# Re-ordering the phase-one SBUF allocations that the expert phase overlays, with a matching wait on the scalar engine

A Trainium2 kernel in raw Bass, reviewed for correctness before it was run.

## The reference

~~~python
import numpy as np
import jax
import jax.numpy as jnp
def _softmax(x, axis=-1):
    return jax.nn.softmax(x, axis=axis)
def _gelu(x):
    return jax.nn.gelu(x, approximate=True)
def _silu(x):
    return jax.nn.silu(x)
def _sigmoid(x):
    return jax.nn.sigmoid(x)
def _layernorm(x, axis=-1, eps=1e-05):
    m = jnp.mean(x, axis=axis, keepdims=True)
    v = jnp.var(x, axis=axis, keepdims=True)
    return (x - m) / jnp.sqrt(v + eps)
def _scatter_add(tgt, idx, src, axis=0):
    return tgt.at[idx].add(src)
def _segment_sum(src, seg, n):
    return jax.ops.segment_sum(src, seg, n)
kernel_name = 'mk_seq_postln_d1_jaxref_r4_9dc92a'
def setup_inputs(seed: int=0):
    np.random.seed(seed)
    _w = jnp.asarray
    def _L0_attn_setup():
        import jax, jax.numpy as jnp
        import numpy as np
        D_MODEL = 256
        D_STATE = 64
        EXPAND = 2
        D_INNER = D_MODEL * EXPAND
        DT_RANK = 32
        B, L = (4, 1024)
        key = jax.random.key(seed)
        ks = jax.random.split(key, 8)
        s = lambda fan_in: 1.0 / np.sqrt(fan_in)
        return {'x': jax.random.normal(ks[0], (B, L, D_MODEL), dtype=jnp.float32), 'W_in': jax.random.uniform(ks[1], (2 * D_INNER, D_MODEL), minval=-s(D_MODEL), maxval=s(D_MODEL)), 'conv_w': jax.random.uniform(ks[2], (D_INNER, 1, 4), minval=-s(4), maxval=s(4)), 'conv_b': jax.random.uniform(ks[3], (D_INNER,), minval=-s(4), maxval=s(4)), 'W_x': jax.random.uniform(ks[4], (DT_RANK + 2 * D_STATE, D_INNER), minval=-s(D_INNER), maxval=s(D_INNER)), 'W_dt': jax.random.uniform(ks[5], (D_INNER, DT_RANK), minval=-s(DT_RANK), maxval=s(DT_RANK)), 'b_dt': jax.random.uniform(ks[6], (D_INNER,), minval=-s(DT_RANK), maxval=s(DT_RANK)), 'W_out': jax.random.uniform(ks[7], (D_MODEL, D_INNER), minval=-s(D_INNER), maxval=s(D_INNER))}
    _L0_attn_in = _L0_attn_setup()
    def _L0_ffn_setup():
        import jax, jax.numpy as jnp
        import numpy as np
        E = 16
        K = 4
        NG = 4
        TG = 2
        SCALE = 2.5
        NORM_TOPK = True
        H = 256
        I = 128
        SH_I = I * 2
        B, S = (2, 512)
        key = jax.random.key(seed)
        ks = jax.random.split(key, 9)
        def w(k, shape, fan_in):
            return jax.random.normal(k, shape, jnp.float32) * (1.0 / np.sqrt(fan_in))
        return {'hidden_states': jax.random.normal(ks[0], (B, S, H), jnp.float32), 'gate_w': w(ks[1], (E, H), H), 'gate_bias': jnp.zeros((E,), jnp.float32), 'Wg': w(ks[2], (E, I, H), H), 'Wu': w(ks[3], (E, I, H), H), 'Wd': w(ks[4], (E, H, I), I), 'Ws_g': w(ks[5], (SH_I, H), H), 'Ws_u': w(ks[6], (SH_I, H), H), 'Ws_d': w(ks[7], (H, SH_I), SH_I)}
    _L0_ffn_in = _L0_ffn_setup()
    _d = {'L0_attn_x': _L0_attn_in['x'], 'L0_attn_W_in': _L0_attn_in['W_in'], 'L0_attn_conv_w': _L0_attn_in['conv_w'], 'L0_attn_conv_b': _L0_attn_in['conv_b'], 'L0_attn_W_x': _L0_attn_in['W_x'], 'L0_attn_W_dt': _L0_attn_in['W_dt'], 'L0_attn_b_dt': _L0_attn_in['b_dt'], 'L0_attn_W_out': _L0_attn_in['W_out'], 'L0_ffn_gate_w': _L0_ffn_in['gate_w'], 'L0_ffn_gate_bias': _L0_ffn_in['gate_bias'], 'L0_ffn_Wg': _L0_ffn_in['Wg'], 'L0_ffn_Wu': _L0_ffn_in['Wu'], 'L0_ffn_Wd': _L0_ffn_in['Wd'], 'L0_ffn_Ws_g': _L0_ffn_in['Ws_g'], 'L0_ffn_Ws_u': _L0_ffn_in['Ws_u'], 'L0_ffn_Ws_d': _L0_ffn_in['Ws_d']}
    _x0 = _d['L0_attn_x']
    _d['L0_attn_x'] = jax.random.normal(jax.random.fold_in(jax.random.key(seed), 1), (2, 2048, 256), dtype=_x0.dtype)
    del _x0
    return _d
def reference(L0_attn_x, L0_attn_W_in, L0_attn_conv_w, L0_attn_conv_b, L0_attn_W_x, L0_attn_W_dt, L0_attn_b_dt, L0_attn_W_out, L0_ffn_gate_w, L0_ffn_gate_bias, L0_ffn_Wg, L0_ffn_Wu, L0_ffn_Wd, L0_ffn_Ws_g, L0_ffn_Ws_u, L0_ffn_Ws_d):
    def _L0_attn_ref(x, W_in, conv_w, conv_b, W_x, W_dt, b_dt, W_out):
        import jax, jax.numpy as jnp
        import numpy as np
        D_MODEL = 256
        D_STATE = 64
        EXPAND = 2
        D_INNER = D_MODEL * EXPAND
        DT_RANK = 32
        B, L = (4, 1024)
        Bsz, Lseq, _ = x.shape
        d_inner = W_in.shape[0] // 2
        shortcut = x
        xz = jnp.einsum('bld,ed->ble', x, W_in)
        xs, z = (xz[..., :d_inner], xz[..., d_inner:])
        xc = jax.lax.conv_general_dilated(xs.transpose(0, 2, 1), conv_w, (1,), [(3, 0)], dimension_numbers=('NCH', 'OIH', 'NCH'), feature_group_count=d_inner)
        xc = jax.nn.silu(xc + conv_b[None, :, None]).transpose(0, 2, 1)
        xp = jnp.einsum('ble,fe->blf', xc, W_x)
        dt = xp[..., :DT_RANK]
        a = jax.nn.softplus(jnp.einsum('blr,er->ble', dt, W_dt) + b_dt)
        y = xc * a
        out = jnp.einsum('ble,de->bld', y * jax.nn.silu(z), W_out)
        return out + shortcut
    def _L0_ffn_ref(hidden_states, gate_w, gate_bias, Wg, Wu, Wd, Ws_g, Ws_u, Ws_d):
        import jax, jax.numpy as jnp
        import numpy as np
        E = 16
        K = 4
        NG = 4
        TG = 2
        SCALE = 2.5
        NORM_TOPK = True
        H = 256
        I = 128
        SH_I = I * 2
        B, S = (2, 512)
        x = hidden_states
        b, s, h = x.shape
        n = b * s
        xf = x.reshape(n, h)
        logits = xf @ gate_w.T
        scores = jax.nn.sigmoid(logits)
        sfc = scores + gate_bias
        epg = E // NG
        grp = sfc.reshape(n, NG, epg)
        g_scores = jax.lax.top_k(grp, 2)[0].sum(-1)
        _, gidx = jax.lax.top_k(g_scores, TG)
        gmask = jax.nn.one_hot(gidx, NG, dtype=sfc.dtype).sum(1)
        emask = jnp.repeat(gmask, epg, axis=1)
        masked = jnp.where(emask > 0, sfc, -jnp.inf)
        _, topk_idx = jax.lax.top_k(masked, K)
        topk_w = jnp.take_along_axis(scores, topk_idx, axis=1)
        if K > 1 and NORM_TOPK:
            topk_w = topk_w / (topk_w.sum(-1, keepdims=True) + 1e-20)
        topk_w = topk_w * SCALE
        cw = (jax.nn.one_hot(topk_idx, E, dtype=topk_w.dtype) * topk_w[..., None]).sum(1)
        hg = jnp.einsum('nh,eih->nei', xf, Wg)
        hu = jnp.einsum('nh,eih->nei', xf, Wu)
        act = jax.nn.silu(hg) * hu
        y = jnp.einsum('nei,ne,ehi->nh', act, cw, Wd)
        shared = jax.nn.silu(xf @ Ws_g.T) * (xf @ Ws_u.T) @ Ws_d.T
        y = y + shared
        return (x + y.reshape(b, s, h)).astype(hidden_states.dtype)
    x = L0_attn_x
    x = _layernorm(x + _L0_attn_ref(x, L0_attn_W_in, L0_attn_conv_w, L0_attn_conv_b, L0_attn_W_x, L0_attn_W_dt, L0_attn_b_dt, L0_attn_W_out), axis=-1)
    x = _layernorm(x + _L0_ffn_ref(x, L0_ffn_gate_w, L0_ffn_gate_bias, L0_ffn_Wg, L0_ffn_Wu, L0_ffn_Wd, L0_ffn_Ws_g, L0_ffn_Ws_u, L0_ffn_Ws_d), axis=-1)
    return x
_drawn_inputs = setup_inputs
def setup_inputs(seed=0):
    import zlib
    import numpy as np
    out = dict(_drawn_inputs(seed))
    spreads = {'L0_ffn_gate_bias': (0.0, 0.1)}
    factors = {'L0_attn_W_x': 6.592, 'L0_attn_W_dt': 6.322, 'L0_attn_b_dt': 5.03}
    for name, (base, spread) in spreads.items():
        noise = np.random.default_rng([zlib.crc32(name.encode()), seed]).standard_normal(out[name].shape)
        drawn = base * np.exp(spread * noise) if base else spread * noise
        out[name] = jnp.asarray(drawn.astype(out[name].dtype))
    for name, factor in factors.items():
        out[name] = (out[name] * factor).astype(out[name].dtype)
    return out
~~~

## The kernel before

This version read memory that it had not written, or went out of bounds:

~~~text
RuntimeError: Attempt to read data for sbuf tensor sel (id: 78) accessed memory that's potentially conflicting with
  - ew_d_hi (line 48, 
~~~

Parts that the change does not touch are left out, as marked.

~~~python
import concourse.bass as bass
from concourse import mybir
from contextlib import ExitStack
P = 128
F32 = mybir.dt.float32
F32R = mybir.dt.float32r
BF16 = mybir.dt.bfloat16
I32 = mybir.dt.int32
ALU = mybir.AluOpType
ACT = mybir.ActivationFunctionType
AX_X = mybir.AxisListType.X
EPS = 1e-5
SCALE = 2.5
TOP = 4
GROUPS_KEPT = 2
CAP_STEP = 2e38
RSQRT_MAGIC = float(0x5F3759DF)
NEWTON = 3
EXP_MAX = 2.0 ** 60
def mamba_moe(nc, x_tok, x_T, w_in_T, conv_w, conv_b, w_x_T, w_dt_T, b_dt, w_out_T,
              gate_w_T, gate_bias, wg_T, wu_T, wd_T, ws_g_T, ws_u_T, ws_d_T, out, seq_len):
    N, D = x_tok.shape
    DI = w_in_T.shape[1] // 2
    R = w_dt_T.shape[0]
    TAPS = conv_w.shape[2]
    E, _, I = wg_T.shape
    SH = ws_d_T.shape[0]
    T = 512
    NT = N // T
    SUB = T // P
    KD, KI, KS = D // P, DI // P, SH // P
    NG = 4
    EG = E // NG
    ROW = D + 2 * E
    HALVES = 2
    HT = NT // HALVES
    CAP = N // HALVES + P
    IDLE = E * CAP
    HALF = IDLE + P
    RING = 4
    HTILES = -(-(N // HALVES * TOP // P + E) // (SUB * RING)) * SUB * RING
    NTILES = HALVES * HTILES
    HALO = TAPS - 1
    x_buf = nc.dram_tensor("x_buf", (HALVES * HALF, ROW), F32).ap()
    y_buf = nc.dram_tensor("y_buf", (TOP * N, D), F32).ap()
    with ExitStack() as ctx:
        def sb(name, shape, dt=F32, scope=ctx):
            return scope.enter_context(nc.sbuf_tensor(name, shape, dt))
        def sem(name):
            return ctx.enter_context(nc.semaphore(name))
        psum = ctx.enter_context(nc.psum_tensor("psum", [P, 8, T], F32))
        res = sb("res", [P, N // P, D])
        ident = sb("ident", [P, P])
        counts = sb("counts", [P, NT + HALVES, E])
        pad_row = sb("pad_row", [P, ROW])
        region = sb("region", [P, E])
        ntile_i = sb("ntile_i", [P, E], I32)
        row_step = sb("row_step", [P, E])
        ends = [sb(f"ends{i}", [P, 8 + E]) for i in range(3)]
        tile_no = sb("tile_no", [P, 1])
        ntile, is_past, past_step = (ends[i][:, 8:8 + E] for i in (2, 0, 1))
        tile_ef, tile_row = sb("tile_ef", [P, 1]), sb("tile_row", [P, 1])
        tile_e = sb("tile_e", [1, NTILES], I32)
        tile_at = sb("tile_at", [1, NTILES], I32)
        pad_at = sb("pad_at", [1, HALVES * E], I32)
        row = [sb(f"row{i}", [P, SUB, ROW]) for i in range(2)]
        row_id = [sb(f"row_id{i}", [P, SUB, TOP], I32) for i in range(2)]
        NORMED = N // HALVES // P
        o_stats = row[0][:, 0, 0:6 * NORMED].rearrange("p (b s) -> p b s", s=6)
        o_mv = row[0][:, 0, 6 * NORMED:8 * NORMED].rearrange("p (b s) -> p b s", s=2)
        o_var, o_neg_half, o_newton, o_half_bits = (row[0][:, 0, i * NORMED:(i + 1) * NORMED] for i in range(8, 12))
        o_half_bits = o_half_bits.bitcast(I32)
        o_rstd, o_shift = ([row[0][:, 1, i * NORMED:(i + 1) * NORMED] for i in v] for v in ((0, 1), (2, 3)))
        assert 12 * NORMED <= ROW
        p0 = ExitStack()
        raw_gu = sb("raw_gu", [P, E, KD, 2 * I], F32, p0)
        raw_d = sb("raw_d", [P, E, D], F32, p0)
        p1sb = lambda name, shape, dt=F32: sb(name, shape, dt, p0)
        win_hi, win_lo = (p1sb(n, [P, KD, 2 * DI], F32R) for n in ("win_hi", "win_lo"))
        xT = p1sb("xT", [P, KD, T])
        x_hi, x_lo = (p1sb(n, [P, KD, T], F32R) for n in ("x_hi", "x_lo"))
        xc = p1sb("xc", [P, KI, T])
        zs = p1sb("zs", [P, KI, T])
        m = p1sb("m", [P, KI, T])
        sp = p1sb("sp", [P, KI, T])
        KDT = 3 * R + 2
        wx = p1sb("wx", [P, KI, 3 * R])
        wdt = p1sb("wdt", [KDT, DI], F32R)
        wout = p1sb("wout", [P, KI, D])
        dt = p1sb("dt", [KDT, T], F32R)
        halo_x = p1sb("halo_x", [P, KI, HALO])
        halo_kept = p1sb("halo_kept", [P, KI, HALO])
        halo_3, halo_2, halo_1 = (p1sb(f"halo_{n}", [P, KI, n]) for n in (3, 2, 1))
        xtok = p1sb("xtok", [P, SUB, D])
        row.append(p1sb("row2", [P, SUB, ROW]))
        row_id.append(p1sb("row_id2", [P, SUB, TOP], I32))
        ROWS = len(row)
        x1T_hi, x1T_lo = (p1sb(n, [P, KD, T], F32R) for n in ("x1T_hi", "x1T_lo"))
        gw = p1sb("gw", [P, KD, E])
        gw_split = p1sb("gw_split", [P, KD, 2 * E], F32R)
        gw_hi, gw_lo = (gw_split[:, :, i * E:(i + 1) * E] for i in range(2))
        cw_taps = p1sb("cw_taps", [P, KI, TAPS])
        cbias = p1sb("cbias", [P, KI])
        wsd = p1sb("wsd", [P, KS, D])
        gbias = p1sb("gbias", [P, E])
        keep = p1sb("keep", [P, NT])
        tri = p1sb("tri", [P, P], BF16)
        ones = p1sb("ones", [P, P], BF16)
        before = p1sb("before", [P, NG, NG])
        tok_row = p1sb("tok_row", [P, SUB])
        sg = p1sb("sg", [P, KS, T])
        sh = p1sb("sh", [P, KS, T])
        stats = p1sb("stats", [P, SUB, 6])
        mv = p1sb("mv", [P, SUB, 2])
        var, neg_half, rstd, newton, shift = (p1sb(n, [P, SUB]) for n in ("var", "neg_half", "rstd", "newton", "shift"))
        half_bits = p1sb("half_bits", [P, SUB], I32)
        S3 = [P, SUB, E]
        score, sfc, picked = p1sb("score", S3), p1sb("sfc", S3), p1sb("picked", S3)
        above, equal, posn = (p1sb(n, S3) for n in ("above", "equal", "posn"))
        wsel, slots = equal, picked
        sel = p1sb("sel", S3, BF16)
        pair_max, pair_sum = p1sb("pair_max", [P, SUB * NG, 2]), p1sb("pair_sum", [P, SUB * NG, 2])
        g1, g2, gsc = (p1sb(n, [P, SUB * NG]) for n in ("g1", "g2", "gsc"))
        cmp_a, cmp_b = (v[:, :, :].rearrange("p b (g k) -> p b g k", k=NG) for v in (above, posn))
        assert E == NG * NG
        gcap = p1sb("gcap", [P, SUB * NG])
        top8 = p1sb("top8", [P, SUB, 8])
        pos8 = top8
        nabove, wsum = p1sb("nabove", [P, SUB]), p1sb("wsum", [P, SUB])
        ones_f = p1sb("ones_f", S3)
        block_start = p1sb("block_start", S3)
        wsgu_hi, wsgu_lo = (p1sb(n, [P, KD, 2 * SH], F32R) for n in ("wsgu_hi", "wsgu_lo"))
        p0.close()
        p2 = ctx.enter_context(ExitStack())
        p2sb = lambda name, shape, dt=F32: sb(name, shape, dt, p2)
        t_hi, t_lo = ([p2sb(f"{n}{i}", [P, KD, T], F32R) for i in range(2)] for n in ("t_hi", "t_lo"))
        g_act = p2sb("g_act", [P, SUB, I])
        e_act = p2sb("e_act", [P, SUB, I])
        a_hi, a_lo = p2sb("a_hi", [P, T], F32R), p2sb("a_lo", [P, T], F32R)
        y_out = [p2sb(f"y_out{i}", [P, SUB, D]) for i in range(2)]
        assert 4 * KD * T + 2 * SUB * I + 2 * T + 2 * SUB * D == E * KD * 2 * I
        ew_d_lo = p2sb("ew_d_lo", [P, E, D], F32R)
        ew_gu_hi, ew_gu_lo = (p2sb(n, [P, E, KD, 2 * I], F32R) for n in ("ew_gu_hi", "ew_gu_lo"))
        y_id = [p2sb(f"y_id{i}", [P, SUB], I32) for i in range(RING)]
        tiles_in = p2sb("tiles_in", [P, RING, SUB, ROW])
        y_in = [p2sb(f"y_in{i}", [P, TOP, D]) for i in range(SUB)]
        ew_d_hi = p2sb("ew_d_hi", [P, E, D], F32R)
        p2.close()
        p3 = ctx.enter_context(ExitStack())
        y_in += [sb(f"y_in{i}", [P, TOP, D], F32, p3) for i in range(SUB, 2 * SUB)]
        win_f = sp[:, :, :].rearrange("p a b -> p (a b)").rearrange("p (k n) -> p k n", k=KD)
        wsgu_f = sh[:, :, :]
        wdt_f = sg[0:KDT, 0, :]
        names = """w_in_in w_x_in w_dt_in w_out_in gate_in w_sgu_in w_sd_in consts_in
            win_h win_l wdt_h wdt_l wdt_step gw_h gw_l wsgu_h wsgu_l
            ones_ready keep_one keep_ready pre_zero id_zero id_ready tri_one tri_ready before_one before_ready const_ready
            xT_in xtok_in x_hi_done x_lo_done x_mm z_mm x_evac z_evac halo_in halo_step halo_done conv_step halo_added
            xc_done m_done
            wx_mm dt_hi dt_lo dt_ones wdt_mm abs_done exp_done ln_done sp_done y_done
            wout_mm ln_in bn bn_mv norm_step norm_ready x1_done xt_mm x1T_h x1T_l
            gate_mm gate_sum gate_exp route_step sel_done rank_mm routed sent0 sent1 sent2
            sgu_mm ssilu h_done sd_mm res_done
            raw_in table_step table_mm table_done pad_at_done pad_ready pads_out ew_hi ew_gu_low ew_d_low
            tile_in0 tile_in1 tile_in2 tile_in3 t_mm t_h t_l gu_mm g_silu e_mul at_mm a_h a_l y_mm
            y_evac y_id_done y_sent0_0 y_sent0_1 y_sent1_0 y_sent1_1
            y_in0 y_in1 y_in2 y_in3 y_in4 y_in5 y_in6 y_in7 y_paired
            y_used0 y_used1 y_used2 y_used3 y_used4 y_used5 y_used6 y_used7 y_paired_dve y_summed
            o_bn o_agg o_norm o_ready o_done stored""".split()
        s = {n: sem(n) for n in names}
        def at_least_alone(eng, name, n):
            if isinstance(n, int):
                return at_least(eng, name, n)
            n = eng.to_reg(n)
            eng.wait_ge(s["ones_ready"], 1)
            eng.wait_ge(s[name], n)
        def at_least(eng, name, n):
            if isinstance(n, int) and n <= 0:
                return
            eng.wait_ge(s[name], n)
        TABLE_STEPS = 16
        def table_bank(h, i):
            at = (3 * SUB + 1) * E + i * HTILES
            return psum[0:1, (3, 5)[h], at:at + HTILES]
        NORM_STEPS = 4 + 3 * NEWTON
        NQ = NTILES // SUB
        def quad(j, u):
            return RING * j + u, u % RING, j + u // RING, u % 2
        def table_values(eng, table, q, most):
            return nc.values_load_multi_w_load_instructions(
                table[0:1, bass.ds(SUB * q, SUB)], engines=(eng.engine,), min_val=0, max_val=most,
                skip_runtime_bounds_check_because="the table is clamped to these bounds")[1]
        def quads_left(j):
            return RING if isinstance(j, int) and j == NB - 1 else 2 * RING
        def is_first(j, u):
            return isinstance(j, int) and j == 0 and u == 0
        HQ, HB = HTILES // SUB, HTILES // SUB // RING
        NB = HALVES * HB
        HG = HT
        assert HB > HG
        def half_of(j, u):
            return ((j if isinstance(j, int) else j.min_val) * RING + u) // HQ
        def group_of(j):
            return j - (NB - HG)
        def each_quad(eng, iteration):
            def body(j):
                for u in range(RING):
                    iteration(j, u)
            body(0)
            with eng.Fori(1, HB) as j:
                body(j)
            for j in range(HB, NB - HG + 1):
                body(j)
            with eng.Fori(NB - HG + 1, NB - 1) as j:
                body(j)
            body(NB - 1)
        def sums_beside(j):
            return (j if isinstance(j, int) else j.min_val) >= NB - HG
        LAG = 2
        def block_beside(j, u):
            first = isinstance(j, int) and j == NB - HG
            if not sums_beside(j) or first and u < LAG:
                return []
            return [(group_of(j) - (u < LAG), (u - LAG) % SUB)]
        blocks_behind = [(HG - 1, i) for i in range(SUB - LAG, SUB)]
        def y_left(eng, j, u):
            q, slot, turn, par = quad(j, u)
            if isinstance(q, int) and q < 0:
                return
            h = half_of(j, u)
            at_least(eng, f"y_sent{par}_{h}", 16 * SUB * (RING // 2 * (turn - h * HB) + slot // 2 + 1))
        def results_sent(eng, h):
            for par in range(2):
                at_least(eng, f"y_sent{par}_{h}", 16 * SUB * HQ // 2)
        def norm_blocks(k):
            return (0, SUB * HG) if k == 0 else (SUB * (HG + k - 1), SUB)
        def slots_of(g):
            n = g - HG
            return [((i + SUB) if n % 2 == 0 else i, n // 2 + 1 if n % 2 == 0 else HG + n // 2 + 1) for i in range(SUB)]
        def sum_of(g, i):
            return psum[:, 2 * (g - HG) + i // 2, (i % 2) * D:(i % 2 + 1) * D]
        PART = E // 4
        gu_parts = [slice(i * PART, (i + 1) * PART) for i in range(4)]
        d_parts = [slice(0, E // 2), slice(E // 2, E)]
        HALO_STEPS = 5
        PAIRS = KI // 2
        def x_bank(c):
            return c % 2
        DT_BANK = 2
# ... lines 249 to 253 left out
        def _(sp_):
# ... lines 255 to 268 left out
            for i in range(3):
                sp_.dma_start(wx[:, :, i * R:(i + 1) * R],
                              w_x_T.rearrange("(k p) n -> p k n", p=P)[:, :, 0:R]).then_inc(s["w_x_in"], 16)
                sp_.dma_start(wdt_f[i * R:(i + 1) * R, :], w_dt_T).then_inc(s["w_dt_in"], 16)
            with nc.allow_non_contiguous_dma(reason="one row of 512 biases, once"):
                for i in range(2):
                    sp_.dma_start(wdt_f[3 * R + i:3 * R + i + 1, :].rearrange("o (c p) -> o c p", p=P),
# ... lines 276 to 300 left out
            EQ = E // SUB
            assert HB - 1 >= EQ
            def rows_sent(h):
                at_least(sp_, "pads_out", 16 * (HALVES + (h + 1) * E))
                for i in range(ROWS):
                    at_least(sp_, f"sent{i}", 16 * SUB * TOP * len(range(i, HT * (h + 1), ROWS)))
            at_least(sp_, "pad_at_done", 1)
            for g in range(EQ):
# ... lines 309 to 314 left out
            def load_results(g, i, u, n):
                at_least(sp_, f"y_used{u}", n - 1)
                sp_.dma_start(y_in[u][:, :, :], y_buf.rearrange("(n p k) d -> p n k d", k=TOP, p=P)
                              [:, bass.ds(SUB * g + i, 1), :, :].squeeze(1)).then_inc(s[f"y_in{u}"], 16)
            def load_tiles(j, u):
# ... lines 320 to 347 left out
        def _(pool):
# ... lines 349 to 359 left out
            nc.gpsimd.affine_select(out=before[:, :, :], in_=before[:, :, :], compare_op=ALU.is_gt, fill=0.0,
                                    base=0, pattern=[[1, NG], [-1, NG]], channel_multiplier=0) \
                     .then_inc(s["before_ready"], 1)
            nc.gpsimd.iota(tok_row[:, :], pattern=[[TOP * (P - 1), SUB]], base=-1, channel_multiplier=TOP,
                           allow_small_or_imprecise_dtypes=True).then_inc(s["const_ready"], 1)
            for v, first in ((counts[:, 0, :], 0), (counts[:, HT + 1, :], HALF), (region[:, :], 0)):
# ... lines 366 to 369 left out
            nc.gpsimd.memset(pad_row[:, 0:D + E], 0.0)
            nc.gpsimd.memset(pad_row[:, D + E:ROW], float(TOP * N)).then_inc(s["pad_ready"], 1)
            def halo(t):
                n = HALO_STEPS * t
# ... lines 374 to 395 left out
            def send(t, blocks=range(SUB)):
                at_least_alone(pool, "routed", t + 1)
                at_least_alone(pool, "x1_done", SUB * (t + 1))
                for b in blocks:
                    for k in range(TOP):
                        nc.gpsimd.indirect_dma_start(
                            out=x_buf, out_offset=bass.IndirectOffsetOnAxis(ap=row_id[t % ROWS][:, b, k:k + 1], axis=0),
                            in_=row[t % ROWS][:, b, :], in_offset=None).then_inc(s[f"sent{t % ROWS}"], 16)
            pool.wait_ge(s["keep_one"], 2)
            pool.wait_ge(s["keep_ready"], N // seq_len)
# ... lines 406 to 421 left out
            for t in range(NT):
                tile(t, t > 1, t == 0, t < NT - 2, t == NT - 1)
            for i in range(len(gu_parts)):
                r = gu_parts[i]
                if i >= 1:
# ... lines 427 to 436 left out
            def send_results(j, u):
# ... lines 438 to 442 left out
                for i in range(SUB):
                    nc.gpsimd.indirect_dma_start(
                        out=y_buf, out_offset=bass.IndirectOffsetOnAxis(ap=y_id[slot][:, i:i + 1], axis=0),
                        in_=y_out[par][:, i, :], in_offset=None, bounds_check=TOP * N - 1, oob_is_err=False) \
                      .then_inc(s[f"y_sent{par}_{half_of(j, u)}"], 16)
            each_quad(pool, send_results)
# ... lines 449 to 456 left out
        def _(pe):
# ... lines 458 to 502 left out
            def transposes(t):
                at_least(pe, "x1_done", SUB * (t + 1))
                for k in range(KD):
                    for b in range(SUB):
                        mm = pe.transpose(psum[:, 4 + k, b * P:(b + 1) * P], row[t % ROWS][:, b, k * P:(k + 1) * P], ident[:, :])
                    mm.then_inc(s["xt_mm"], 1)
            def gate(t):
# ... lines 510 to 644 left out
            def down(j, u, experts):
                q, slot, turn, par = quad(j, u)
                if isinstance(q, int):
                    at_least(pe, "ew_d_low", len(d_parts))
                    at_least(pe, "res_done", 2 * NT)
                at_least(pe, "a_l", q + 1)
# ... lines 651 to 678 left out
            turn_x(0, 1)
            at_least(pe, "ew_gu_low", len(gu_parts))
            gate_up(0, 0, tile_experts(0))
            shared_down(NT - 1)
# ... lines 683 to 685 left out
            for g in range(HG, HALVES * HG):
                for i, (u, n) in enumerate(slots_of(g)):
                    at_least(pe, "y_paired", SUB * g + i + 1 - len(blocks_behind))
                    terms = (res[:, SUB * g + i, :], y_in[u][:, 0, :], y_in[u][:, 1, :])
                    for k, v in enumerate(terms):
                        mm = pe.matmul(sum_of(g, i), ident[:, :], v, start=k == 0, stop=k == len(terms) - 1)
                    mm.then_inc(s[f"y_used{u}"], 1)
        @block.scalar
        def _(act):
            A = nc.scalar.activation
# ... lines 696 to 723 left out
                for c in chunks:
                    at_least(act, "wdt_mm", KI * t + c + 1)
                    at_least(act, "y_done", PAIRS * t)
                    A(sp[:, c, :], psum[:, 4 + c % 2, :], ACT.Abs).then_inc(s["abs_done"], 1)
            def log_part(t, chunks):
                for c in chunks:
                    at_least(act, "abs_done", KI * t + c + 1)
                    A(sp[:, c, :], sp[:, c, :], ACT.Exp, scale=-1.0).then_inc(s["exp_done"], 1)
                for c in chunks:
                    at_least(act, "exp_done", KI * t + c + 1)
                    A(sp[:, c, :], sp[:, c, :], ACT.Ln, bias=1.0).then_inc(s["ln_done"], 1)
            def normalize(t):
                at_least(act, "norm_ready", t + 1)
                at_least(act, f"sent{t % ROWS}", 16 * SUB * TOP * (t // ROWS))
                at_least(act, "res_done", 2 * (t - ROWS + 1))
                for b in range(SUB):
                    A(row[t % ROWS][:, b, 0:D], xtok[:, b, :], ACT.Identity, bias=shift[:, b:b + 1],
                      scale=rstd[:, b:b + 1]).then_inc(s["x1_done"], 1)
            def x1T_high(t):
                at_least(act, "sgu_mm", KS * t)
                at_least(act, "gate_mm", t)
                for k in range(KD):
                    at_least(act, "xt_mm", KD * t + k + 1)
                    A(x1T_hi[:, k, :], psum[:, 4 + k, :], ACT.Copy).then_inc(s["x1T_h"], 1)
            def gate_exp(t):
                at_least(act, "gate_sum", t + 1)
                A(score[:, :, :], score[:, :, :], ACT.Exp, scale=-1.0).then_inc(s["gate_exp"], 1)
            def shared_silu(t, i):
                at_least(act, "sgu_mm", KS * t + i + 1)
                A(sg[:, i, :], psum[:, 6, :], ACT.Silu).then_inc(s["ssilu"], 1)
            def weights_high(i):
                at_least(act, "raw_in", 16 * 3 * E)
                at_least(act, "x_mm", KI * NT)
                at_least(act, "z_mm", KI * NT)
                at_least(act, "m_done", KI * NT)
                at_least(act, "wx_mm", NT)
                A(ew_gu_hi[:, gu_parts[i], :, :], raw_gu[:, gu_parts[i], :, :], ACT.Copy).then_inc(s["ew_hi"], 1)
            def tile(t, first=False, last=False, more=True):
                abs_part(t, range(0, 2))
                if not first:
                    gate_exp(t - 1)
                log_part(t, range(0, 2))
                if not last:
                    conv_in(t + 1, range(0, 2))
                abs_part(t, range(2, KI))
                log_part(t, range(2, KI))
                if last:
                    weights_high(0)
                if not last:
                    silu_z(t + 1, range(0, 2))
                if last:
                    weights_high(1)
                if not first:
                    shared_silu(t - 1, 0)
                if not last:
                    conv_in(t + 1, range(2, 3))
                    silu_xc(t + 1, range(0, 2))
                if last:
                    weights_high(2)
                if not last:
                    conv_in(t + 1, range(3, KI))
                    silu_z(t + 1, range(2, 3))
                normalize(t)
                if not first:
                    shared_silu(t - 1, 1)
                if not last:
                    silu_z(t + 1, range(3, KI))
                    silu_xc(t + 1, range(2, KI))
                x1T_high(t)
                if last:
                    weights_high(3)
                if more:
                    split_x(t + 2)
                if not last:
                    dt_high(t + 1)
                nc.scalar.preload_act_table_set("natural_log_exp_and_others")
                if last:
                    gate_exp(t)
            act.wait_ge(s["w_in_in"], 16)
            A(win_hi[:, :, :], win_f, ACT.Copy).then_inc(s["win_h"], 1)
            split_x(0)
            act.wait_ge(s["consts_in"], 48)
            conv_in(0, range(0, 2))
            silu_z(0, range(0, 2))
            for c in range(2, KI):
                conv_in(0, range(c, c + 1))
                silu_z(0, range(c, c + 1))
            split_x(1)
            silu_xc(0, range(KI))
            act.wait_ge(s["w_dt_in"], 80)
            A(wdt[:, :], wdt_f, ACT.Copy).then_inc(s["wdt_h"], 1)
            dt_high(0)
            act.wait_ge(s["gate_in"], 16)
            A(gw_hi, gw[:, :, :], ACT.Copy).then_inc(s["gw_h"], 1)
            act.wait_ge(s["w_sgu_in"], 32)
            A(wsgu_hi[:, :, :], wsgu_f, ACT.Copy).then_inc(s["wsgu_h"], 1)
            act.wait_ge(s["win_l"], 1)
            act.wait_ge(s["wdt_l"], 1)
            act.wait_ge(s["wsgu_l"], 1)
            nc.scalar.preload_act_table_set("natural_log_exp_and_others")
            for t in range(NT):
                tile(t, t == 0, t == NT - 1, t < NT - 2)
            shared_silu(NT - 1, 0)
            shared_silu(NT - 1, 1)
            at_least(act, "sgu_mm", KS * NT)
            for r in d_parts:
                A(ew_d_hi[:, r, :], raw_d[:, r, :], ACT.Copy).then_inc(s["ew_hi"], 1)
            def x_high(j, u, k):
                q, slot, turn, par = quad(j, u)
                at_least(act, "t_mm", KD * q + k + 1)
                at_least(act, "gu_mm", q - 1)
                A(t_hi[par][:, k, :], psum[:, 2 + k, :], ACT.Copy).then_inc(s["t_h"], 1)
            def gate_silu(j, u):
                q, slot, turn, par = quad(j, u)
                at_least(act, "gu_mm", q + 1)
                at_least(act, "e_mul", SUB * q)
                A(g_act[:, :, :], psum[:, 0:2, :].rearrange("p a (b i) -> p (a b) i", i=2 * I)[:, :, 0:I],
                  ACT.Silu).then_inc(s["g_silu"], 1)
            def act_high(j, u):
                q, slot, turn, par = quad(j, u)
                at_least(act, "at_mm", q + 1)
                at_least(act, "y_mm", q)
                A(a_hi[:, :], psum[:, 4, :], ACT.Copy).then_inc(s["a_h"], 1)
            def result(j, u):
                q, slot, turn, par = quad(j, u)
                at_least(act, "y_mm", q + 1)
                y_left(act, j, u - 2)
                A(y_out[par][:, :, :], psum[:, 6:8, :].rearrange("p a (b d) -> p (a b) d", d=D), ACT.Copy) \
                    .then_inc(s["y_evac"], 1)
            def out_norm(k):
                first, n = norm_blocks(k)
                at_least(act, "o_ready", k + 1)
                for b in range(first, first + n):
                    g, i = b // SUB, b % SUB
                    A(res[:, b, :], sum_of(g, i) if g >= HG else res[:, b, :], ACT.Identity,
                      bias=o_shift[k % 2][:, b - first:b - first + 1],
                      scale=o_rstd[k % 2][:, b - first:b - first + 1]).then_inc(s["o_done"], 1)
                    if i == SUB - 1:
                        at_least(act, "o_done", b + 1)
                        act.dma_start(out.rearrange("(n p) d -> p n d", p=P)[:, b + 1 - SUB:b + 1, :],
                                      res[:, b + 1 - SUB:b + 1, :]).then_inc(s["stored"], 16)
            def iteration(j, u):
                gate_silu(j, u)
                if u + 2 < quads_left(j):
                    for k in range(KD):
                        x_high(j, u + 2, k)
                if not is_first(j, u):
                    result(j, u - 1)
                act_high(j, u)
            at_least(act, "ew_gu_low", len(gu_parts))
            for u in range(2):
                for k in range(KD):
                    x_high(0, u, k)
            each_quad(act, iteration)
            result(NB - 1, RING - 1)
            for k in range(1 + HG):
                out_norm(k)
        @block.vector
        def _(dve):
            V = nc.vector
            def f32(ap):
                return ap.bitcast(F32)
            def inverse_root(v, neg_half, half_bits, y, h, name, n):
                def then(ins):
                    nonlocal n
                    n = n + 1
                    ins.then_inc(s[name], 1)
                    dve.wait_ge(s[name], n)
                V.tensor_scalar(neg_half, v, -0.5, None, ALU.mult).then_inc(s[name], 1)
                n = n + 1
                then(V.tensor_scalar(half_bits, v.bitcast(I32), 1, None, ALU.arith_shift_right))
                then(V.tensor_scalar(y.bitcast(I32), half_bits, -1.0, RSQRT_MAGIC, ALU.mult, ALU.add))
                for i in range(NEWTON):
                    then(V.tensor_tensor(h, y, y, ALU.mult))
                    then(V.tensor_tensor(h, h, neg_half, ALU.mult))
                    then(V.scalar_tensor_tensor(y, h, 1.5, y, ALU.add, ALU.mult))
                return n
            def conv(t, c):
                n = HALO * (KI * t + c)
                at_least(dve, "x_evac", KI * t + c + 1)
                at_least(dve, "halo_in", KI * t + c + 1)
                for d in range(1, HALO + 1):
                    if d > 1:
                        at_least(dve, "conv_step", n + d - 1)
                    V.scalar_tensor_tensor(xc[:, c, d:T], psum[:, x_bank(c), 0:T - d],
                                           taps[:, c, HALO - d:HALO - d + 1], xc[:, c, d:T],
                                           ALU.mult, ALU.add).then_inc(s["conv_step"], 1)
            def conv_halo(t, i):
                at_least(dve, "conv_step", HALO * (KI * t + 2 * i + 2))
                at_least(dve, "halo_done", t + 1)
                c = slice(2 * i, 2 * i + 2)
                V.tensor_tensor(xc[:, c, 0:HALO], xc[:, c, 0:HALO], halo_3[:, c, :], ALU.add) \
                 .then_inc(s["halo_added"], 1)
            def dt_low(t):
                at_least(dve, "dt_hi", t + 1)
                V.tensor_tensor(dt[R:2 * R, :], psum[R:2 * R, 2, :], f32(dt[R:2 * R, :]), ALU.subtract) \
                 .then_inc(s["dt_lo"], 1)
            def softplus(t, i):
                c = slice(2 * i, 2 * i + 2)
                at_least(dve, "ln_done", KI * t + 2 * i + 2)
                V.scalar_tensor_tensor(sp[:, c, :], psum[:, 4:6, :], 0.0, sp[:, c, :],
                                       ALU.max, ALU.add).then_inc(s["sp_done"], 1)
                at_least(dve, "sp_done", PAIRS * t + i + 1)
                at_least(dve, "m_done", KI * t + 2 * i + 2)
                V.tensor_tensor(m[:, c, :], m[:, c, :], sp[:, c, :], ALU.mult).then_inc(s["y_done"], 1)
            def x_low(t):
                at_least(dve, "x_hi_done", t + 1)
                at_least(dve, "x_mm", KI * t)
                at_least(dve, "z_mm", KI * t)
                V.tensor_tensor(x_lo[:, :, :], xT[:, :, :], f32(x_hi[:, :, :]), ALU.subtract) \
                 .then_inc(s["x_lo_done"], 1)
# ... lines 935 to 964 left out
            def residual(t):
                at_least(dve, "x1_done", SUB * (t + 1))
                for h in range(2):
                    at_least(dve, "sd_mm", 2 * t + h + 1)
                    V.scalar_tensor_tensor(res[:, bass.ds(t * SUB + 2 * h, 2), :], row[t % ROWS][:, 2 * h:2 * h + 2, 0:D], 2.0,
                                           psum[:, 6 + h, :].rearrange("p (b d) -> p b d", d=D),
                                           ALU.mult, ALU.add).then_inc(s["res_done"], 1)
            done = [0]
            STEPS = 39
# ... lines 974 to 1014 left out
            def choose(t):
                fourth = top8[:, :, TOP - 1:TOP].to_broadcast([P, SUB, E])
                step(V.tensor_tensor(above[:, :, :], picked[:, :, :], fourth, ALU.is_gt), t, False)
                step(V.tensor_tensor(equal[:, :, :], picked[:, :, :], fourth, ALU.is_equal), t)
# ... lines 1019 to 1021 left out
                step(V.tensor_tensor(posn[:, :, :], posn[:, :, :],
                                     nabove[:, :].unsqueeze(2).to_broadcast([P, SUB, E]), ALU.add), t)
                step(V.scalar_tensor_tensor(posn[:, :, :], posn[:, :, :], float(TOP), equal[:, :, :],
                                            ALU.is_le, ALU.mult), t)
                V.tensor_tensor(sel[:, :, :], posn[:, :, :], above[:, :, :], ALU.add).then_inc(s["sel_done"], 1)
# ... lines 1027 to 1032 left out
                step(V.reciprocal(nabove[:, :], wsum[:, :]), t)
                at_least(dve, f"sent{t % ROWS}", 16 * SUB * TOP * (t // ROWS))
                step(V.scalar_tensor_tensor(row[t % ROWS][:, :, D:D + E], wsel[:, :, :], SCALE,
                                            nabove[:, :].unsqueeze(2).to_broadcast([P, SUB, E]),
                                            ALU.mult, ALU.mult), t, False)
                step(V.scalar_tensor_tensor(row[t % ROWS][:, :, D + E:ROW], slots[:, :, :], float(TOP * T * t),
                                            tok_row[:, :].unsqueeze(2).to_broadcast([P, SUB, E]),
                                            ALU.add, ALU.add), t)
            def place(t):
# ... lines 1042 to 1050 left out
                for b in range(SUB):
                    step(V.max(pos8[:, b, :], posn[:, b, :]), t, b == SUB - 1)
                V.tensor_scalar(row_id[t % ROWS][:, :, :], pos8[:, :, 0:TOP], 1.0, None, ALU.subtract).then_inc(s["routed"], 1)
                assert done[0] == STEPS, done[0]
            def table(h):
# ... lines 1056 to 1158 left out
            dve.wait_ge(s["const_ready"], 5)
            dve.wait_ge(s["pre_zero"], 3 + len(ends))
            for t in range(NT):
                tile(t, t == 0, t == NT - 1, t < NT - 2)
# ... lines 1163 to 1243 left out
            def down_low(i):
                at_least(dve, "ew_hi", len(gu_parts) + i + 1)
                r = d_parts[i]
                V.tensor_tensor(ew_d_lo[:, r, :], raw_d[:, r, :], f32(ew_d_hi[:, r, :]), ALU.subtract) \
# ... lines 1248 to 1264 left out
_ORDER = ("x_tok x_T w_in_T conv_w conv_b w_x_T w_dt_T b_dt w_out_T gate_w_T gate_bias "
          "wg_T wu_T wd_T ws_g_T ws_u_T ws_d_T").split()
def kernel(L0_attn_x, L0_attn_W_in, L0_attn_conv_w, L0_attn_conv_b, L0_attn_W_x, L0_attn_W_dt, L0_attn_b_dt,
# ... lines 1268 to 1297 left out
    for name in _ORDER:
        a = np.ascontiguousarray(laid[name])
        arrays[f"in_{name}"] = a
        args.append(nc.dram_tensor(f"in_{name}", a.shape, mb.dt.from_np(a.dtype), kind="ExternalInput").ap())
    out = nc.dram_tensor("out_dram", x.shape, mb.dt.from_np(x.dtype), kind="ExternalOutput").ap()
# ... lines 1303 to 1306 left out
~~~

## The change

The kernel reuses the SBUF of its Mamba, shared-expert and routing phase (`p0`) for the expert phase (`p2`). The change allocates the third row buffer `row2` last in `p0`. The routing temporaries then move down, out from under `ew_d_hi`, and `ew_d_hi` lands only on the shared-expert weights and on `row2`. The scalar engine additionally waits until every send out of `row2` has completed before it writes `ew_d_hi`.

~~~diff
--- before.py
+++ after.py
@@ -91,11 +91,9 @@
         halo_x = p1sb("halo_x", [P, KI, HALO])
         halo_kept = p1sb("halo_kept", [P, KI, HALO])
         halo_3, halo_2, halo_1 = (p1sb(f"halo_{n}", [P, KI, n]) for n in (3, 2, 1))
         xtok = p1sb("xtok", [P, SUB, D])
-        row.append(p1sb("row2", [P, SUB, ROW]))
         row_id.append(p1sb("row_id2", [P, SUB, TOP], I32))
-        ROWS = len(row)
         x1T_hi, x1T_lo = (p1sb(n, [P, KD, T], F32R) for n in ("x1T_hi", "x1T_lo"))
         gw = p1sb("gw", [P, KD, E])
         gw_split = p1sb("gw_split", [P, KD, 2 * E], F32R)
         gw_hi, gw_lo = (gw_split[:, :, i * E:(i + 1) * E] for i in range(2))
@@ -129,8 +127,10 @@
         nabove, wsum = p1sb("nabove", [P, SUB]), p1sb("wsum", [P, SUB])
         ones_f = p1sb("ones_f", S3)
         block_start = p1sb("block_start", S3)
         wsgu_hi, wsgu_lo = (p1sb(n, [P, KD, 2 * SH], F32R) for n in ("wsgu_hi", "wsgu_lo"))
+        row.append(p1sb("row2", [P, SUB, ROW]))
+        ROWS = len(row)
         p0.close()
         p2 = ctx.enter_context(ExitStack())
         p2sb = lambda name, shape, dt=F32: sb(name, shape, dt, p2)
         t_hi, t_lo = ([p2sb(f"{n}{i}", [P, KD, T], F32R) for i in range(2)] for n in ("t_hi", "t_lo"))
@@ -825,8 +825,9 @@
                 tile(t, t == 0, t == NT - 1, t < NT - 2)
             shared_silu(NT - 1, 0)
             shared_silu(NT - 1, 1)
             at_least(act, "sgu_mm", KS * NT)
+            at_least(act, "sent2", 16 * SUB * TOP * len(range(2, NT, ROWS)))
             for r in d_parts:
                 A(ew_d_hi[:, r, :], raw_d[:, r, :], ACT.Copy).then_inc(s["ew_hi"], 1)
             def x_high(j, u, k):
                 q, slot, turn, par = quad(j, u)
~~~

## The check

The check is the build for the chip, then a run in the instruction-level simulator with its race detector on. The run must end, and the outputs must be finite and agree with the reference within bounds. The ways it can end:

A. it passes
B. a data race: two accesses to the same memory (SBUF, PSUM or DRAM) that nothing orders, a PSUM bank conflict among them
C. a semaphore race: a wait that different increments can meet, or an increment or clear that is not ordered with a wait and can change what the wait sees
D. deadlock or hang: instructions wait on each other for ever, whether the build finds the cycle, the simulator stops, or the run times out
E. NaN or inf turns up in an output or on the way
F. wrong values: finite, but they differ from the reference by more than the check allows
G. a read of memory that was never written or still holds another tile's data, or an access out of bounds
H. the build refuses the kernel: no space, an operand or instruction that the hardware rules do not allow, or a check of the builder such as low-precision accumulation
I. the chip stops the program with an error

## The review, before the run

Offsets are bytes per partition from the common `p0`/`p2` base. They assume stack allocation and sizes rounded to 32 bytes.

**Old fault.** In `p2`, `ew_gu_lo` ends at 114688, `tiles_in` is 114816–133248, `y_in0..3` are 133248–149632 and `ew_d_hi` is 149632–166016. In the old order `sel` sat near 150816, inside `ew_d_hi`. ACT wrote `ew_d_hi` after `sgu_mm` only, while routing of tile 7 still used `sel`. This matches the message.

**New layout.** Everything after `xtok` falls by 4608 bytes, except `row2`; `row_id2` falls with it, to 124672–124736.
- `x1T_hi`/`x1T_lo` are 124736–132928.
- `gw_split` ends at 133312.
- `sel` is 146208–146336 and `block_start` ends at 147552.
- `wsgu_hi`/`wsgu_lo` are 147552–155744.
- `row2` is 155744–160352.

So `ew_d_hi` now covers only the tail of `wsgu_hi`, all of `wsgu_lo`, and `row2`. No routing temporary remains under it.

**`wsgu_*` under `ew_d_hi`.** PE is the last reader. `at_least(act, "sgu_mm", KS * NT)` closes it.

**`row2` under `ew_d_hi`.** It is used at t = 2 and t = 5.
- Sends: each tile issues SUB*TOP = 16 DMAs of 16, so 256. The new wait is 16*4*4*len(range(2, 8, 3)) = 512, exactly both tiles. A full count is what shows a DMA has finished.
- ACT's own writes in `normalize` precede `x1_done` 24, which precedes the sends.
- The DVE writes of `D:ROW` precede `routed`, which precedes the sends.
- `transposes(5)` on PE precedes the tile 7 shared matmuls.
- `residual(5)`: `normalize(7)` waits only for `res_done` 10, which covers tiles 0–4. However, `residual` reads banks 6 and 7, and the shared gate matmul reuses bank 6 (`psum[:, 6, :]` in `shared_silu`). The tile 7 `sgu_mm` should therefore come after `residual(6)`. The PE wait is in left-out lines but was needed before this change too.

**Deadlock.** `send(5)` needs `routed` 6 and `x1_done` 24. Neither depends on ACT passing the new wait. No cycle.

**Routing data under `y_in2/3`.** `load_results` reads `y_buf` only once results have been sent. Those results follow the phase-one programs of PE, DVE and ACT, and `down` waits for `res_done` 2*NT. Safe.

**`x1T_*`, `gw`, `gw_split` under `tiles_in`.** Slot 2 is 124032–128640 and slot 3 is 128640–133248. Before, slot 3 already held `x1T_hi`; now slot 2 holds most of it and slot 3 holds `x1T_lo` and the gate weights. The first loads of both slots must wait for the tile 7 shared and gate matmuls. The guards are in left-out lines of the sync program. Apart from 64 bytes of `row_id2`, this layout is what the kernel would have with only two row buffers, which suggests guards written for it. That is an inference.

**Least trusted place: `row_id2` in slot 2.** The indirect DMAs of tile 5 read it as their offsets. `rows_sent(0)` waits for `sent2` 256, tile 2 only. No visible sync wait reaches 512 before half 1, and the new 512 wait is on ACT. Unless a left-out line before the first slot 2 load covers it, a happens-before detector could report that pair. In time the sends finish well before the load. The old layout put both `row2` and `row_id2` under `tiles_in`, so it needed the same guard, and the change removes nothing from the sync program.

**Space.** About 46400 persistent bytes plus 166016 is 212416, under about 212,800. The `p0` total is unchanged.

**Rotation by three.** `t // ROWS` sends and `2 * (t - ROWS + 1)` residuals are the right counts for t = 3..7.

**Numerics and semaphores.** No arithmetic changes. `sent2` gains only a wait at its final value.

Chances: A 0.59, B 0.19, C 0.02, D 0.04, E 0.02, F 0.04, G 0.08, H 0.01, I 0.01.

Forecast: A

## The result

The version failed with a data race.

~~~text
RaceCondition: Single-core race (core 0)
WRITE(tiles_in) without proper synchronization with prior op READ(row_id2) that updates sent2 to 272, but this WRITE only waited on sent2 >= 256. The current op is SDMA packets on HWDGE queue of SP (qSPDynamicHW) engines 0,1,2,3,4,5,6,7,8,9,10,11,12,13,14,15 (#107 on engine 0).
Prior Instruction I-1709 :  PL DMACopy out=[dt.float32@x_buf_set:[[288, 69888], [1, 288]]] in=[dt.float32@row2_set:[[1152, 128], [1, 288]], dt.int32@row_id2_set:[[16, 128], [1, 1]], R[Pool_last_index_1707]] queue=qPoolDynamic mode=Copy oob_is_err=True cce_op=AluOpType.bypass single_packet=False ant_dge_precooked=False  update:S[sent2]+=16
Current Instruction I-350 :  SP DMACopy out=[dt.float32@tiles_in_set+2304:[[4608, 128], [1, 288]], R64[SP_bcreg0_lo:SP_bcreg0_hi]] in=[dt.float32@x_buf_set:R[SP_tmp_348][[288, 128], [1, 288]], R64[SP_bcreg0_lo:SP_bcreg0_hi]] queue=qSPDynamicHW mode=Copy oob_is_err=True cce_op=AluOpType.bypass single_packet=False ant_dge_precooked=True  update:S[tile_in2]+=16
~~~

## The repair

A later version passed the same check. Against the failing version:

~~~diff
--- before.py
+++ after.py
@@ -86,19 +86,18 @@
         KDT = 3 * R + 2
         wx = p1sb("wx", [P, KI, 3 * R])
         wdt = p1sb("wdt", [KDT, DI], F32R)
         wout = p1sb("wout", [P, KI, D])
         dt = p1sb("dt", [KDT, T], F32R)
         halo_x = p1sb("halo_x", [P, KI, HALO])
         halo_kept = p1sb("halo_kept", [P, KI, HALO])
         halo_3, halo_2, halo_1 = (p1sb(f"halo_{n}", [P, KI, n]) for n in (3, 2, 1))
         xtok = p1sb("xtok", [P, SUB, D])
-        row_id.append(p1sb("row_id2", [P, SUB, TOP], I32))
         x1T_hi, x1T_lo = (p1sb(n, [P, KD, T], F32R) for n in ("x1T_hi", "x1T_lo"))
         gw = p1sb("gw", [P, KD, E])
         gw_split = p1sb("gw_split", [P, KD, 2 * E], F32R)
         gw_hi, gw_lo = (gw_split[:, :, i * E:(i + 1) * E] for i in range(2))
         cw_taps = p1sb("cw_taps", [P, KI, TAPS])
         cbias = p1sb("cbias", [P, KI])
         wsd = p1sb("wsd", [P, KS, D])
         gbias = p1sb("gbias", [P, E])
         keep = p1sb("keep", [P, NT])
@@ -123,18 +122,19 @@
         assert E == NG * NG
         gcap = p1sb("gcap", [P, SUB * NG])
         top8 = p1sb("top8", [P, SUB, 8])
         pos8 = top8
         nabove, wsum = p1sb("nabove", [P, SUB]), p1sb("wsum", [P, SUB])
         ones_f = p1sb("ones_f", S3)
         block_start = p1sb("block_start", S3)
         wsgu_hi, wsgu_lo = (p1sb(n, [P, KD, 2 * SH], F32R) for n in ("wsgu_hi", "wsgu_lo"))
         row.append(p1sb("row2", [P, SUB, ROW]))
+        row_id.append(p1sb("row_id2", [P, SUB, TOP], I32))
         ROWS = len(row)
         p0.close()
         p2 = ctx.enter_context(ExitStack())
         p2sb = lambda name, shape, dt=F32: sb(name, shape, dt, p2)
         t_hi, t_lo = ([p2sb(f"{n}{i}", [P, KD, T], F32R) for i in range(2)] for n in ("t_hi", "t_lo"))
         g_act = p2sb("g_act", [P, SUB, I])
         e_act = p2sb("e_act", [P, SUB, I])
         a_hi, a_lo = p2sb("a_hi", [P, T], F32R), p2sb("a_lo", [P, T], F32R)
         y_out = [p2sb(f"y_out{i}", [P, SUB, D]) for i in range(2)]
~~~

## Which parts matter

Each of these was run through the same check:

- only the part of the repair at lines 95 to 95 (from `row_id.append(p1sb("row_id2", [P, SUB, TOP], I32))`) of the failing version: was refused by the build ("IndexError: list index out of range /   line 346, in mamba_moe: @block.gpsimd /   line 422, in _: tile(t, t > 1, t == 0, t < NT - 2, t == NT - 1)")
- only the part of the repair at lines 132 to 132 (from `ROWS = len(row)`) of the failing version: was refused by the build ("ValueError: Tensor name 'row_id2' already used (TensorDebugInfo(tensor_name='row_id2', format='NHC', shape=VecI64([128, 4, 4]))) /   line 1305, in kernel: mamba_moe(nc, *args, out, seq) /   line 132, in mamba_moe: row_id.append(p1sb("row_id2", [P, SUB, TOP], I32))")

## Why

**The lines.** `row2` moves to the end of `p0`. `row_id.append(p1sb("row_id2", [P, SUB, TOP], I32))` stays directly behind `xtok`. With allocation as a stack and sizes rounded to 32 bytes, `row_id2` lands at bytes 124672–124736 per partition from the common base of `p0` and `p2`. `tiles_in` occupies 114816–133248 in `p2`. Its slot 2 is 124032–128640, so `row_id2` lies inside it.

**The message agrees.**
- The write starts at element 2304 of `tiles_in`. One slot is SUB*ROW = 4*288 = 1152 elements, so 2304 is slot 2, block 0. It increments `tile_in2`.
- It covers 288 elements, bytes 124032–125184, which contain `row_id2`.
- The reader is an indirect DMA of the Pool engine that takes its row offsets from `row_id2`. It brings `sent2` to 272.

**Which trip.** With NT = 8 and three row buffers, `sent2` counts the sends of tiles 2 and 5. Each tile issues SUB*TOP = 16 DMAs of 16, which is 256. The increment to 272 is therefore the 17th, the first send of tile 5. Its offset operand starts at element 0 of `row_id2`, which fits b = 0, k = 0.

**Why nothing orders the two.** `rows_sent(h)` waits for `len(range(i, HT * (h + 1), ROWS))` tiles. For h = 0 and i = 2 that is range(2, 4, 3), one tile, or 256. This is enough for the half of `x_buf` that the load reads. It says nothing about the offsets of tile 5, which sit under the load's destination. The message gives the same number: the write "only waited on sent2 >= 256".

The other visible waits on `sent2`, in `normalize` and before the row writes on DVE, use `t // ROWS`, so they reach at most 256, at t = 5. The wait added on ACT does reach 512. It stands in front of the writes of `ew_d_hi`, and the message shows that the slot 2 load does not inherit it.

**The repair.** `row_id2` is allocated after `row2`. By the same arithmetic it moves to 160288–160352, under `ew_d_hi` (149632–166016). The only writer shown over it there is ACT's copy into `ew_d_hi`. That copy follows `at_least(act, "sent2", 16 * SUB * TOP * len(range(2, NT, ROWS)))`, which is 512, all 32 DMAs. One wait now covers both SBUF operands of those DMAs. The order is real, so this is a cure and does not merely silence the check.

The deleted line and the added line are one move. Deleting alone leaves `row_id` with two entries, and the build stops with an IndexError. Adding alone repeats the tensor name, and the build refuses it. These two runs show that neither half can stand alone. They do not isolate a cause further. Nothing else is in the repair.

**Alternative, not run.** The layout could stay if SP waited for `sent2` >= 512 before its first load into slot 2.

**Not settled.** By the layout, the version before the change already had `row2` under slots 2 and 3 and `row_id2` under slot 3. It stopped first on `sel`, so no run shows whether it would have raced too. The call sites of `rows_sent` and `load_tiles` are in left-out lines.

## On a chip

The order is missing on a chip as well: the Trainium skill, "DMA: Bandwidth & Descriptors", gives the completion semaphore as the ordering a kernel author has between DMAs. A load that landed after DVE wrote tile 5's row numbers and before the sends had taken them as offsets would leave row contents (activation bits, or the zeros of a padding row) in place of row numbers, so rows would go to wrong places in `x_buf` or out of bounds; that consequence rests on the code. Nothing shown tells whether the timing would ever let this happen.

## The review in hindsight

The review named the cause and chose another letter. Under "Least trusted place" it put `row_id2` in slot 2, identified tile 5's indirect DMAs as the readers, and computed that `rows_sent(0)` reaches only 256. It also noted that the 512 wait is on ACT. The tool reported this pair, with the same 256 for the wait.

The step that went wrong is: "The old layout put both `row2` and `row_id2` under `tiles_in`, so it needed the same guard, and the change removes nothing from the sync program." It took for granted that a guard existed because the earlier version needed one. That version had failed on `sel`, so it was no evidence that its `tiles_in` overlays were ordered.

A second inference, drawn for `x1T_*` and the gate weights with `row_id2` set apart, was not at fault, but its consequence for `row_id2` was not drawn. If the guards fitted a layout with two row buffers, the 64 bytes of `row_id2` were exactly what they would not cover.

"In time the sends finish well before the load" rests on no line and is no answer to a detector that asks for an order. The visible waits on `sent2` could be listed: at most 256 everywhere except `rows_sent(1)` and the new ACT line. The diff itself added 512 for one operand of these DMAs, while the other operand of the same DMAs stayed under a different writer. The lines of the sync program around the slot 2 loads are left out, so certainty was not available.

## What to carry to other kernels

When an allocation order changes the overlay of two phases, list for every moved and every remaining buffer which later tensor now covers it, and find the wait in that tensor's writer. An indirect DMA reads both its data and its offset table, and a write to either from an engine or another queue must be ordered after its completion. A wait that is enough for the data a load fetches need not be enough for the SBUF the load overwrites. An earlier version that failed elsewhere proves nothing about guards behind the point where it stopped.
